# A change to a kernel

A Trainium2 kernel in raw Bass. Each change is traced through the code before it is run; then its result is given, and at the end why.

## The inputs

From the reference program:

~~~python
kernel_name = 'mk_perceiver_d1_seqx_r4_5a2f39'
~~~

The reference program's inputs, by name, type and shape:

~~~text
x: float32 [2, 256, 512]
ctx_2048: float32 [2, 4096, 512]
itok_BxS_0_1023: int32 [2, 256]
L0_xattn_W_kvc: float32 [512, 128]
L0_xattn_W_dq: float32 [512, 192]
L0_xattn_W_uq: float32 [192, 2048]
L0_xattn_W_qr: float32 [192, 1024]
L0_xattn_W_uk: float32 [128, 2048]
L0_xattn_W_kr: float32 [128, 64]
L0_xattn_W_uv: float32 [128, 2048]
L0_xattn_W_o: float32 [2048, 512]
L0_attn_Wq: float32 [512, 1024]
L0_attn_Wk: float32 [512, 512]
L0_attn_Wv: float32 [512, 512]
L0_attn_Wo: float32 [1024, 512]
L0_ffn_w_gate: float32 [1408, 512]
L0_ffn_w_up: float32 [1408, 512]
L0_ffn_w_down: float32 [512, 1408]
L0_ffn_up_reorder_index: int32 [512]
L0_ffn_down_reorder_index: int32 [1408]
~~~

## The kernel

This version passes the check below. Parts that the changes do not touch are left out, as marked.

~~~python
from contextlib import ExitStack, contextmanager
import numpy as np
import concourse.bass as bass
from concourse import mybir
F32 = mybir.dt.float32
BF16 = mybir.dt.bfloat16
I32 = mybir.dt.int32
U32 = mybir.dt.uint32
ALU = mybir.AluOpType
ACT = mybir.ActivationFunctionType
AX = mybir.AxisListType
P = 128
B, S, D = 2, 256, 512
LK = 4096
NT = B * S // P
TPB = S // P
DC = D // P
# ... lines 18 to 20 left out
WIN = LOOKBACK + 1
GQ = P // H
NG = P // GQ
GK = WIN * GQ
GN = 96
XSCALE = 1.0 / float(np.sqrt(np.float32(HD + R)))
NEG = -1e30
NH, NKV, AD = 16, 8, 64
REP = NH // NKV
SOFTCAP = 50.0
ASCALE = 256.0 ** -0.5
VW = 96
FI = 1408
FT = FI // NT
# ... lines 35 to 41 stand in the diff
        self.name, self.sem, self.step, self.n, self.base = name, sem, step, 0, 0
class Mark:
    def __init__(self, line, n, path):
        self.line, self.n, self.path = line, n, path
class Counter:
    def __init__(self, nc, es, plan):
        self.nc, self.es, self.plan = nc, es, plan
        self.new = {"K": {}, "opened": {}}
        self.lines, self.gates, self.stack, self.iters = {}, [], [], {}
        self.seen = {}
        self.eng = {"PE": nc.tensor, "ACT": nc.scalar, "DVE": nc.vector, "POOL": nc.gpsimd, "SP": nc.sync}
        self.spare = es.enter_context(nc.semaphore("s_spare"))
        for e in ("PE", "ACT", "DVE", "POOL"):
            self.line(e, 1)
    def line(self, name, step, software=False):
        assert not self.stack, "a line has to be made outside of the loops"
        ln = Line(name, self.es.enter_context(self.nc.semaphore("s_" + name)), step)
        self.lines[name] = ln
        off = 0 if software else max([k.get(name, 0) for k in self.plan["K"].values()] + [0])
        if off:
            self.nc.sync.sem_inc(ln.sem, off)
        ln.base = off
        return ln
# ... lines 65 to 67 left out
    def done(self, line, ins, *gates):
        ln = self.lines[line]
        ins.then_inc(ln.sem, ln.step)
        ln.n += ln.step
        m = Mark(ln, ln.n, self.path)
        for g in gates:
            g.opened[-1][line] = m
        return m
    def wait(self, engs, *gates):
        for e in engs.split():
            for g in gates:
                for d in range(len(g.opened) - 1, -1, -1):
                    for m in g.opened[d].values():
                        self.wait_mark(e, m)
                    if g.opened[d]:
                        break
                    if d > 0:
                        for m in self.plan["opened"].get(self.stack[d - 1][0], {}).get(g.name, {}).values():
                            self.wait_mark(e, m, prev=True)
    def wait_mark(self, eng, mark, prev=False):
        key = (eng, mark.line.name, mark.path, prev)
        if self.seen.get(key, -1) >= mark.n:
            return
        self.seen[key] = mark.n
        ln = self.lines[mark.line.name]
        v = mark.n + ln.base
        active = {x[0]: x[1] for x in self.stack}
        expr = None
        for lp in mark.path:
            k = self.plan["K"].get(lp, {}).get(mark.line.name, 0)
            if lp in active:
                if k:
                    expr = active[lp] * k if expr is None else expr + active[lp] * k
            else:
                v += (self.iters[lp] - 1) * k
        if prev:
            v -= self.plan["K"].get(mark.path[-1], {}).get(mark.line.name, 0)
        self.eng[eng].wait_ge(ln.sem, v if expr is None else expr + v)
    def hold(self, *engs):
        for e in engs:
            self.eng[e].sem_inc(self.spare, 1)
    @contextmanager
    def loop(self, name, n):
        if self.stack:
            self.hold(*self.eng)
        start = {k: ln.n for k, ln in self.lines.items()}
        with self.nc.Fori(0, n) as i:
            self.iters[name] = n
            self.stack.append((name, i))
            self.seen = {}
            for g in self.gates:
                g.opened.append({})
            yield i
            self.new["opened"][name] = {}
            for g in self.gates:
                inner = g.opened.pop()
                if inner:
                    self.new["opened"][name][g.name] = inner
                    g.opened[-1].update(inner)
            self.stack.pop()
            self.seen = {}
        ks = {}
        for k, ln in self.lines.items():
            d = ln.n - start.get(k, ln.n)
            ks[k] = d
            ln.n += d * (n - 1)
        self.new["K"][name] = ks
# ... lines 135 to 142 left out
        self.full, self.free = Gate(c, name + " full"), Gate(c, name + " free")
    def __getitem__(self, k):
        return self.t[k]
class Ring:
    def __init__(self, bufs):
        self.bufs, self.i, self.depth = bufs, 0, None
    def take(self):
        c = self.bufs[0].c
        if self.depth != c.path:
            self.depth, self.i = c.path, 0
        b = self.bufs[self.i % len(self.bufs)]
        self.i += 1
        return b
def build(nc, a, out, plan):
    with ExitStack() as es:
        c = Counter(nc, es, plan)
        T, A, V, G, SP = nc.tensor, nc.scalar, nc.vector, nc.gpsimd, nc.sync
        def sb(name, shape, dt=F32, scope=None):
            return Buf(c, name, (scope or es).enter_context(nc.sbuf_tensor(name, shape, dt)))
        banks = Ring([Buf(c, f"ps{i}", es.enter_context(nc.psum_tensor(f"ps{i}", [P, 512], F32))) for i in range(7)])
        psO = Buf(c, "psO", es.enter_context(nc.psum_tensor("psO", [P, 512], F32)))
        def dma_line(buf, software=False):
            ln = "d_" + buf.name
            if ln not in c.lines:
                c.line(ln, 16, software)
            return ln
        def load(buf, dst, src, eng="SP"):
            ln = dma_line(buf)
            h = c.eng[eng]
            with nc.allow_non_contiguous_dma(reason="strided weight or index layouts"):
                return c.done(ln, h.dma_start(dst, src), buf.full)
        wait, done = c.wait, c.done
        turn = [0]
        def evac(dst, dst_ap, bank, bank_ap, eng=None):
            if eng is None:
                eng = ("ACT", "DVE")[turn[0] % 2]
                turn[0] += 1
            wait(eng, bank.full)
            if eng == "ACT":
                ins = A.activation(dst_ap, bank_ap, ACT.Copy)
            else:
                ins = V.tensor_copy(dst_ap, bank_ap)
            return done(eng, ins, dst.full, bank.free)
        ident = sb("ident", [P, P])
        x1 = sb("x1", [P, NT * D])
        tab = sb("tab", [P, NT * P])
        half = sb("half", [P, 1])
        hN = sb("hN", [P, D])
        hT = sb("hT", [P, D])
        st = sb("st", [P, 12])
        wq = sb("wq", [P, DC * NH * AD])
# ... lines 194 to 200 stand in the diff
            done("DVE", V.bn_stats(st[:, 0:6], xin), st.full)
            wait("DVE", st.full)
            c.hold("DVE")
            done("DVE", V.bn_aggr(st[:, 6:8], st[:, 0:6]), st.full)
            wait("DVE", st.full)
            done("DVE", V.tensor_scalar(st[:, 8:9], st[:, 7:8], EPS, None, ALU.add), st.full)
            wait("POOL", st.full)
# ... lines 208 to 214 stand in the diff
            wait("PE", hN.full)
            wait("PE", ident.full)
            for k in range(DC):
                ins = T.transpose(ps[:, k * P:(k + 1) * P], hN[:, k * P:(k + 1) * P], ident[:])
            done("PE", ins, ps.full, hN.free)
            wait("ACT", hT.free)
            evac(hT, hT[:], ps, ps[:], "ACT")
        def matmuls(parts, *gates):
            for o, terms in parts:
                for n, (l, rh) in enumerate(terms):
                    ins = T.matmul(o, l, rh, start=n == 0, stop=n == len(terms) - 1)
            return done("PE", ins, *gates)
        def rope(ps, heads, cs, sn, ra, rb, dst, dst_ap):
# ... lines 228 to 235 left out
            done("DVE", V.tensor_tensor(av, xv, cs.unsqueeze(1).to_broadcast([P, heads, AD]), ALU.mult), ra.full)
            for d0, s0 in ((0, hf), (hf, 0)):
                m = done("DVE", V.tensor_tensor(bv[:, :, d0:d0 + hf], xv[:, :, s0:s0 + hf],
                                              sn[:, d0:d0 + hf].unsqueeze(1).to_broadcast([P, heads, hf]), ALU.mult), rb.full, ps.free)
            wait("POOL", ra.full)
            wait("POOL", rb.full)
            done("POOL", G.tensor_tensor(dst_ap.rearrange("p (h c d) -> p h c d", h=heads, c=2),
                                       av.unsqueeze(2).to_broadcast([P, heads, 2, AD]),
                                       bv.unsqueeze(2).to_broadcast([P, heads, 2, AD]), ALU.add), dst.full, ra.free, rb.free)
        with ExitStack() as xs:
# ... lines 246 to 273 left out
            done("DVE", V.tensor_copy(seg[:, 0:NT], segi[:]), seg.full)
            wait("DVE", seg.full)
            done("DVE", V.tensor_copy(seg[:, NT:NT + 1], seg[:, 0:1]), seg.full)
            wait("DVE", seg.full)
            done("DVE", V.tensor_scalar(beg[:], seg[:], -float(LOOKBACK), 0.0, ALU.add, ALU.max), beg.full)
            wait("DVE", beg.full)
            done("DVE", V.tensor_scalar(beg[:], beg[:], float(LK - WIN), None, ALU.min), beg.full)
            wait("DVE", beg.full)
            done("DVE", V.tensor_tensor(upos[:], seg[:, 0:NT], beg[:, 0:NT], ALU.subtract), upos.full)
            def gather(t):
# ... lines 284 to 286 left out
                done("DVE", V.tensor_tensor(idxc[:], beg[:, bass.ds(t, 1)], bstart[:, bass.ds(t, 1)], ALU.add), idxc.full)
                done("DVE", V.tensor_copy(idxr[:], beg[:, bass.ds(t, 1)]), idxr.full)
                for buf, idx, src in ((cg, idxc, a["ctx"].rearrange("b s d -> (b s) d")), (rt, idxr, a["ktab"])):
                    ln = dma_line(buf, software=True)
                    wait("POOL", buf.free)
# ... lines 292 to 303 left out
            wait("SP", wqr_hi.full)
# ... lines 305 to 307 left out
            wait("DVE", ident.full)
            done("DVE", V.tensor_copy(eg[:].rearrange("p (q h) -> p q h", h=H),
                                    ident[:].unsqueeze(2).to_broadcast([P, P, H])), eg.full)
            with ExitStack() as hs:
# ... lines 312 to 320 left out
                with c.loop("heads", H // HU) as hi:
                    for s in range(HU):
                        w = sets[s]
                        col = hi * (HU * HD) + s * HD
                        for k, src in (("uq_lo", a["W_uq"][0:QLO, bass.ds(col, HD)]),
# ... lines 326 to 329 left out
                            wait("SP", w[k].free)
# ... lines 331 to 341 left out
                        pg = banks.take()
                        wait("PE", pg.free)
# ... lines 344 to 347 left out
                        pv = banks.take()
                        wait("PE", pv.free)
# ... lines 350 to 352 left out
            for e in ("PE", "ACT", "DVE", "POOL", "SP"):
                for o in ("PE", "ACT", "DVE"):
                    c.wait_mark(e, Mark(c.lines[o], c.lines[o].n, ()))
# ... lines 356 to 374 left out
            for b_ in (kc, kr):
                zeroed = done("POOL", G.memset(b_[:, NG * GK:], 0.0), b_.full)
            for e in ("PE", "ACT", "DVE"):
                c.wait_mark(e, zeroed)
            def by_hq(buf, h0, n):
                return buf[:].rearrange("p (q h) -> p h q", h=H)[:, h0:h0 + n, :]
            with c.loop("tiles", NT) as ti:
                xin = x1[:, bass.ds(ti * D, D)]
# ... lines 383 to 387 left out
                done("DVE", V.tensor_scalar(mtmp[:, 0:GK], pat[:, GK:], uc, NEG, ALU.is_gt, ALU.mult), mtmp.full)
                done("DVE", V.tensor_scalar(mtmp[:, GK:], pat[:, GK:], uc, -float(LOOKBACK), ALU.subtract, ALU.is_lt), mtmp.full)
                wait("DVE", mtmp.full)
                m1 = done("DVE", V.scalar_tensor_tensor(mtmp[:, GK:], mtmp[:, GK:], NEG, mtmp[:, 0:GK], ALU.mult, ALU.add), mtmp.full)
                wait("DVE", mtmp.full)
                done("DVE", V.tensor_tensor(msk[:, 0:GK], mtmp[:, GK:], pat[:, 0:GK], ALU.add), msk.full, mtmp.free)
                wait("PE", cg.full)
                wait("ACT DVE", kc.free)
                for s in range(WIN // 3):
                    cb = ct.take()
                    wait("ACT DVE", cb.free)
                    for jj in range(3):
                        ps = banks.take()
                        wait("PE", ps.free)
                        for k in range(DC):
                            o = (3 * s + jj) * D + k * P
                            ins = T.transpose(ps[:, k * P:(k + 1) * P], cg[:, o:o + P], ident[:])
# ... lines 405 to 413 left out
                    src = ps[:, 0:3 * P].rearrange("p (j g q) -> p j g q", j=3, g=NG)
                    dst = kc[:, 0:NG * GK].rearrange("p (g j q) -> p j g q", g=NG, j=WIN)[:, 3 * s:3 * s + 3]
# ... lines 416 to 418 left out
                for s in range(WIN // 3):
                    ps = banks.take()
                    wait("PE", ps.free)
                    for jj in range(3):
                        ins = T.transpose(ps[:, jj * P:(jj + 1) * P], rt[:, (3 * s + jj) * P:(3 * s + jj + 1) * P], ident[:])
# ... lines 424 to 466 left out
                    done("DVE", V.tensor_tensor(kr[:, s * 3 * P:(s + 1) * 3 * P], ps[:, 0:3 * P],
                                              rtT[:, s * 3 * P:(s + 1) * 3 * P], ALU.mult), kr.full, ps.free, rtT.free)
                wait("ACT DVE", qr.free)
                wait("PE", qn.full)
                for n in range(4):
                    ps = banks.take()
                    wait("PE", ps.free)
                    for i in range(4):
                        ins = T.transpose(ps[:, i * P:(i + 1) * P], qn[:, (4 * n + i) * P:(4 * n + i + 1) * P], ident[:])
# ... lines 476 to 482 left out
                def scores(n):
# ... lines 484 to 491 left out
                    sv = ps[:, 0:4 * GN].rearrange("p (g k) -> p g k", g=4)[:, :, 0:GK]
                    pv = p[:].rearrange("p (g k) -> p g k", g=4)
# ... lines 494 to 496 left out
                    done("DVE", V.tensor_reduce(s[:, 0:4], sv, AX.X, ALU.max), s.full)
                    wait("DVE", s.full)
                    done("DVE", V.tensor_tensor(pv, sv, s[:, 0:4].unsqueeze(2).to_broadcast([P, 4, GK]), ALU.subtract), p.full, ps.free)
# ... lines 500 to 502 left out
                    done("DVE", V.tensor_reduce(s[:, 4:8], pv, AX.X, ALU.add), s.full)
# ... lines 504 to 507 left out
                    done("POOL", G.tensor_tensor(pv, pv, s[:, 8:12].unsqueeze(2).to_broadcast([P, 4, GK]), ALU.mult), p.full, s.free)
                    return p
                def values(n, p):
# ... lines 511 to 513 left out
                    for i in range(4):
                        ins = T.transpose(ps[0:GK, i * P:(i + 1) * P], p[:, i * GK:(i + 1) * GK], ident[:])
# ... lines 516 to 525 left out
                def key_rows(n):
                    ps = banks.take()
                    wait("PE", ps.free)
                    for i in range(4):
                        g = 4 * n + i
                        ins = T.transpose(ps[0:GK, i * P:(i + 1) * P], kc[:, g * GK:(g + 1) * GK], ident[:])
# ... lines 532 to 549 left out
                wait("PE", psO.free)
# ... lines 551 to 553 left out
                matmuls([(psO[:], [(ov[:, h, :], vo[:, h * D:(h + 1) * D]) for h in range(H)])], psO.full, oc.free)
                wait("DVE", psO.full)
                done("DVE", V.tensor_tensor(xin, psO[:], xin, ALU.add), x1.full, psO.free)
        for e in ("PE", "ACT", "DVE", "POOL", "SP"):
            for o in ("PE", "ACT", "DVE", "POOL", "d_cg", "d_rt"):
                c.wait_mark(e, Mark(c.lines[o], c.lines[o].n, ()))
        qwg = sb("qwg", [P, DC * FI], BF16)
        qwu = sb("qwu", [P, DC * FI], BF16)
        qwd = sb("qwd", [P, NFC * D], BF16)
        wsg = sb("wsg", [P, FI])
        wsu = sb("wsu", [P, FI])
# ... lines 565 to 611 stand in the diff
            wao = ssb("wao", [P, 8 * D])
            sn = ssb("sn", [P, NH * 2 * AD])
            kn2 = ssb("kn2", [P, NKV * P])
            sa, sbb = ssb("sa", [P, 512]), ssb("sbb", [P, 512])
            qT = ssb("qT", [P, NH * S])
            kT = ssb("kT", [P, NKV * S])
            v1 = ssb("v1", [P, TPB * NKV * VW])
            px = Ring([ssb(f"px{i}", [P, 3 * REP * P]) for i in range(2)])
            tri = ssb("tri", [P, P])
# ... lines 621 to 635 stand in the diff
            load(tri, tri[:], a["tri"])
            v1v = v1[:].rearrange("p (x w) -> p x w", w=VW)
            done("DVE", V.memset(v1v[:, :, AD:AD + 1], 1.0), v1.full)
            vz = done("DVE", V.memset(v1v[:, :, AD + 1:], 0.0), v1.full)
# ... lines 640 to 687 stand in the diff
                with c.loop("btiles", TPB) as t:
                    ti = b * TPB + t
                    xin = x1[:, bass.ds(ti * D, D)]
                    layer_norm(xin)
                    transpose_h()
                    wait("PE", hT.full)
                    for w in (wq, wk, wv):
                        wait("PE", w.full)
                    cos, sin = tab[:, bass.ds(ti * P, AD)], tab[:, bass.ds(ti * P + AD, AD)]
                    wait("POOL", sn.free)
                    for n in range(2):
                        ps = banks.take()
                        wait("PE", ps.free)
                        matmuls([(ps[:], [(hT[:, k * P:(k + 1) * P], wq[:, k * 1024 + n * 512:k * 1024 + (n + 1) * 512])
                                              for k in range(DC)])], ps.full, hT.free)
                        rope(ps, 8, cos, sin, sa, sbb, sn, sn[:, n * 1024:(n + 1) * 1024])
                    ps = banks.take()
                    wait("PE", ps.free)
                    matmuls([(ps[:], [(hT[:, k * P:(k + 1) * P], wk[:, k * 512:(k + 1) * 512]) for k in range(DC)])], ps.full, hT.free)
                    wait("DVE", ps.full)
                    wait("DVE", kn2.free)
                    kv = ps[:].rearrange("p (h d) -> p h d", h=NKV)
                    ko = kn2[:].rearrange("p (h d) -> p h d", h=NKV)
                    done("DVE", V.tensor_tensor(ko[:, :, 0:AD], kv, cos.unsqueeze(1).to_broadcast([P, NKV, AD]), ALU.mult), kn2.full)
                    for d0, s0 in ((0, AD // 2), (AD // 2, 0)):
                        done("DVE", V.tensor_tensor(ko[:, :, AD + d0:AD + d0 + AD // 2], kv[:, :, s0:s0 + AD // 2],
                                                  sin[:, d0:d0 + AD // 2].unsqueeze(1).to_broadcast([P, NKV, AD // 2]), ALU.mult), kn2.full, ps.free)
                    ps = banks.take()
                    wait("PE", ps.free)
                    matmuls([(ps[:], [(hT[:, k * P:(k + 1) * P], wv[:, k * 512:(k + 1) * 512]) for k in range(DC)])], ps.full, hT.free)
                    evac(v1, v1[:, bass.ds(t * (NKV * VW), NKV * VW)].rearrange("p (h w) -> p h w", w=VW)[:, :, 0:AD], ps,
                         ps[:].rearrange("p (h d) -> p h d", h=NKV), "ACT")
                    wait("PE", kn2.full)
                    for n in range(2):
                        ps = banks.take()
                        wait("PE", ps.free)
                        for i in range(4):
                            ins = T.transpose(ps[:, i * P:(i + 1) * P], kn2[:, (4 * n + i) * P:(4 * n + i + 1) * P], ident[:])
                        done("PE", ins, ps.full, kn2.free)
                        evac(kT, kT[:].rearrange("p (h s) -> p h s", s=S)[:, 4 * n:4 * n + 4, bass.ds(t * P, P)], ps,
                             ps[:].rearrange("p (h q) -> p h q", h=4))
                    wait("PE", sn.full)
                    for n in range(4):
                        ps = banks.take()
                        wait("PE", ps.free)
                        for i in range(4):
                            ins = T.transpose(ps[:, i * P:(i + 1) * P], sn[:, (4 * n + i) * P:(4 * n + i + 1) * P], ident[:])
# ... lines 735 to 741 stand in the diff
                wait("DVE", yn.free)
                def att_scores(kh):
                    q3 = qT[:, kh * REP * S:(kh + 1) * REP * S].rearrange("p (r q) -> p r q", r=REP)
                    p0 = banks.take()
                    wait("PE", p0.free)
                    matmuls([(p0[:], [(kT[:, kh * S:kh * S + P], qT[:, kh * REP * S:(kh + 1) * REP * S])])], p0.full, kT.free, qT.free)
                    p1 = banks.take()
                    wait("PE", p1.free)
                    matmuls([(p1[:, 0:REP * P], [(kT[:, kh * S + P:(kh + 1) * S], q3[:, :, P:S])])], p1.full, kT.free, qT.free)
# ... lines 751 to 753 left out
                    done("ACT", A.activation(x[:, 0:REP * S], p0[:], ACT.Tanh, scale=ASCALE / SOFTCAP), x.full, p0.free)
                    wait("ACT", p1.full)
                    done("ACT", A.activation(x[:, REP * S:], p1[:, 0:REP * P], ACT.Tanh, scale=ASCALE / SOFTCAP), x.full, p1.free)
                    wait("ACT", x.full)
                    done("ACT", A.activation(x[:], x[:], ACT.Exp, scale=SOFTCAP), x.full)
# ... lines 759 to 762 left out
                    for d in (d0, d1):
                        done("POOL", G.tensor_tensor(d, d, tri[:].unsqueeze(1).to_broadcast([P, REP, P]), ALU.mult), x.full)
                    return x
                def att_values(kh, x):
                    y = banks.take()
                    wait("PE", y.free)
                    wait("PE", x.full)
                    va, vb = v1[:, kh * VW:(kh + 1) * VW], v1[:, (NKV + kh) * VW:(NKV + kh + 1) * VW]
                    parts = [(y[:, r * VW:(r + 1) * VW], [(x[:, r * S:r * S + P], va)]) for r in range(REP)]
                    parts += [(y[:, (REP + r) * VW:(REP + r + 1) * VW],
                               [(x[:, r * S + P:(r + 1) * S], va), (x[:, REP * S + r * P:REP * S + (r + 1) * P], vb)])
                              for r in range(REP)]
                    matmuls(parts, y.full, x.free, v1.free)
                    rd = rden.take()
                    wait("DVE", y.full)
                    wait("DVE", rd.free)
                    yv = y[:, 0:2 * REP * VW].rearrange("p (t r w) -> p t r w", t=TPB, w=VW)
                    done("DVE", V.reciprocal(rd[:], y[:, AD:AD + (2 * REP - 1) * VW + 1:VW]), rd.full)
                    wait("DVE", rd.full)
# ... lines 782 to 792 stand in the diff
                    wait("ACT DVE", yT.free)
                    for n in range(2):
                        ps = banks.take()
                        wait("PE", ps.free)
                        for i in range(4):
                            o = qt * NH * AD + (4 * n + i) * P
                            ins = T.transpose(ps[:, i * P:(i + 1) * P], yn[:, o:o + P], ident[:])
                        done("PE", ins, ps.full, yn.free)
                        evac(yT, yT[:, n * 512:(n + 1) * 512], ps, ps[:])
                    wait("PE", psO.free)
                    wait("PE", yT.full)
                    matmuls([(psO[:], [(yT[:, k * P:(k + 1) * P], wao[:, k * D:(k + 1) * D]) for k in range(8)])], psO.full, yT.free)
                    xo = x1[:, bass.ds(b * (TPB * D) + qt * D, D)]
                    wait("DVE", psO.full)
                    done("DVE", V.tensor_tensor(xo, psO[:], xo, ALU.add), x1.full, psO.free)
# ... lines 808 to 895 stand in the diff
    f = np.float32
    half = R // 2
    inv = (1.0 / 10000.0 ** (np.arange(half, dtype=np.float64) / half)).astype(f)
    ang = (np.arange(LK, dtype=f)[:, None] * inv).astype(f)
    cos, sin = np.cos(ang), np.sin(ang)
    ktab = np.concatenate([cos, cos, -sin, sin], axis=1).astype(f)
    q = np.arange(P)
    own = np.where((np.arange(GK)[None, :] % GQ) == (q[:, None] % GQ), 0.0, NEG)
    place = np.broadcast_to(np.arange(GK) // GQ, (P, GK))
    tiles = np.minimum(np.arange(NT + 1), NT) % NT
    return {
        "eye": np.eye(P, dtype=f),
        "tri": np.triu(np.ones((P, P), f)),
        "ktab": ktab,
        "qtab": np.concatenate([ktab[:S]] * B, axis=0),
        "pat": np.concatenate([own, place], axis=1).astype(f),
        "bstart": np.broadcast_to((tiles // TPB * LK).astype(f), (P, NT + 1)).copy(),
    }
NAMES = {
# ... lines 915 to 918 left out
    "w_gate": "L0_ffn_w_gate", "w_up": "L0_ffn_w_up", "w_down": "L0_ffn_w_down",
    "d_idx": "L0_ffn_down_reorder_index",
}
def kernel(**inputs):
# ... lines 923 to 932 left out
    _, plan = program({"K": {}, "opened": {}})
    nc, _ = program(plan)
    r = run(nc, [arrays], core_ids=[0])
    return r.results[0]["out_0"]
~~~

## The check

Each version is built for the chip and then run in the instruction-level simulator with its race detector on. The run must end, and the outputs must be finite and agree with the reference within bounds. A version can fail by a data race, a semaphore race, a deadlock, NaN or inf, wrong values, a read of memory that it has not written, or a refusal by the build. The simulator fills memory that was never written with NaN and refuses most reads of bytes that still belong to an earlier tile.

## Change 1, to the kernel above

~~~diff
--- before.py
+++ after.py
@@ -35,7 +35,6 @@
 FCH = [(0, 128), (128, 128), (256, 96)]
 NFC = NT * len(FCH)
 FP8_MAX = 448.0
-FCOLS = [(0, 512), (512, 512), (1024, 384)]
 EPS = 1e-5
 class Line:
     def __init__(self, name, sem, step):
@@ -194,7 +193,7 @@
         load(ident, ident[:], a["eye"])
         load(x1, x1[:].rearrange("p (t d) -> p t d", t=NT), a["x"].rearrange("b (t p) d -> p (b t) d", p=P))
         done("POOL", G.memset(half[:], -0.5), half.full)
-        def layer_norm(xin):
+        def layer_norm(xin, st=st, hN=hN):
             wait("DVE", x1.full)
             wait("POOL", half.full)
             wait("DVE", st.free)
@@ -208,7 +207,7 @@
             done("POOL", G.tensor_tensor(st[:, 9:10], st[:, 8:9], half[:], ALU.pow), st.full)
             wait("DVE", hN.free)
             wait("DVE", st.full)
-            m = done("DVE", V.tensor_scalar(hN[:], xin, st[:, 6:7], st[:, 9:10], ALU.subtract, ALU.mult), hN.full, st.free, x1.free)
+            done("DVE", V.tensor_scalar(hN[:], xin, st[:, 6:7], st[:, 9:10], ALU.subtract, ALU.mult), hN.full, st.free, x1.free)
         def transpose_h():
             ps = banks.take()
             wait("PE", ps.free)
@@ -565,47 +564,43 @@
         wsd = sb("wsd", [P, D])
         identb = sb("identb", [P, P], BF16)
         ones = sb("ones", [P, P])
-        yq, mq = sb("yq", [P, FI]), sb("mq", [P, FI])
-        qs = sb("qs", [P, 4])
         done("DVE", V.tensor_copy(identb[:], ident[:]), identb.full)
         done("POOL", G.memset(ones[:], 1.0), ones.full)
         zeroed = done("POOL", G.memset(qwd[:], 0.0), qwd.full)
-        def quantise(src, src_ap, n, rows, dst, dst_ap, *gates):
-            wait("DVE", src.full)
-            wait("DVE", qs.free)
-            done("DVE", V.tensor_reduce(qs[0:rows, 0:1], src_ap, AX.X, ALU.max, apply_absolute_value=True), qs.full)
-            wait("DVE", qs.full)
-            done("DVE", V.reciprocal(qs[0:rows, 1:2], qs[0:rows, 0:1]), qs.full)
-            wait("DVE", qs.full)
-            done("DVE", V.tensor_scalar(qs[0:rows, 3:4], qs[0:rows, 1:2], FP8_MAX, None, ALU.mult), qs.full)
-            done("DVE", V.tensor_scalar(qs[0:rows, 2:3], qs[0:rows, 0:1], 1.0 / FP8_MAX, None, ALU.mult), qs.full)
-            y, m = yq[0:rows, 0:n], mq[0:rows, 0:n]
-            wait("ACT", yq.free)
-            wait("DVE", mq.free)
-            wait("ACT", src.full)
-            wait("ACT", qs.full)
-            done("ACT", A.activation(y, src_ap, ACT.Copy, scale=qs[0:rows, 3:4]), yq.full, src.free, qs.free)
-            wait("DVE", yq.full)
-            done("DVE", V.tensor_scalar(m.bitcast(U32), y.bitcast(U32), 0x7F800000, 0x00400000,
-                                      ALU.bitwise_and, ALU.bitwise_or), mq.full)
-            wait("DVE", mq.full)
-            done("DVE", V.tensor_scalar(m, m, 1.5 * 2.0 ** -6, 2.0 ** 20, ALU.max, ALU.mult), mq.full)
-            wait("POOL", mq.full)
-            wait("POOL", yq.full)
-            done("POOL", G.tensor_tensor(y, y, m, ALU.add), yq.full)
-            wait("DVE", yq.full)
-            wait("DVE", dst.free)
-            return done("DVE", V.tensor_tensor(dst_ap, y, m, ALU.subtract), dst.full, yq.free, mq.free, *gates)
-        def spread(scale_ap, rows, dst, dst_ap):
-            wait("DVE", dg.free)
-            wait("DVE", ident.full)
-            done("DVE", V.tensor_scalar(dg[0:rows, 0:rows], ident[0:rows, 0:rows], scale_ap, None, ALU.mult), dg.full, qs.free)
+        def quant_scale(src, src_ap, segs, y, y_ap, s):
+            rows = src_ap.shape[0]
+            sv = src_ap.rearrange("p (s n) -> p s n", s=segs)
+            yv = y_ap.rearrange("p (s n) -> p s n", s=segs)
+            top, mul, inv, sc = (s[0:rows, i * 2:i * 2 + segs] for i in range(4))
+            wait("DVE", src.full, s.free)
+            done("DVE", V.tensor_reduce(top, sv, AX.X, ALU.max, apply_absolute_value=True), s.full)
+            wait("DVE", s.full)
+            done("DVE", V.reciprocal(inv, top), s.full)
+            wait("DVE", s.full)
+            done("DVE", V.tensor_scalar(mul, inv, FP8_MAX, None, ALU.mult), s.full)
+            scaled = done("DVE", V.tensor_scalar(sc, top, 1.0 / FP8_MAX, None, ALU.mult), s.full)
+            wait("ACT", src.full, s.full, y.free)
+            for i in range(segs):
+                done("ACT", A.activation(yv[:, i], sv[:, i], ACT.Copy, scale=mul[:, i:i + 1]), y.full, src.free, s.free)
+            return sc
+        def quant_magic(y, y_ap, m, m_ap):
+            wait("DVE", y.full, m.free)
+            done("DVE", V.tensor_scalar(m_ap.bitcast(U32), y_ap.bitcast(U32), 0x7F800000, 0x00400000,
+                                        ALU.bitwise_and, ALU.bitwise_or), m.full)
+            wait("DVE", m.full)
+            done("DVE", V.tensor_scalar(m_ap, m_ap, 1.5 * 2.0 ** -6, 2.0 ** 20, ALU.max, ALU.mult), m.full)
+            wait("POOL", m.full, y.full)
+            done("POOL", G.tensor_tensor(y_ap, y_ap, m_ap, ALU.add), y.full)
+        def quant_out(y, y_ap, m, m_ap, dst, dst_ap):
+            wait("DVE", y.full, m.full, dst.free)
+            done("DVE", V.tensor_tensor(dst_ap, y_ap, m_ap, ALU.subtract), dst.full, y.free, m.free)
+        def spread(s, scale_ap, rows, dst, dst_ap, dg):
+            wait("DVE", dg.free, s.full, ident.full)
+            done("DVE", V.tensor_scalar(dg[0:rows, 0:rows], ident[0:rows, 0:rows], scale_ap, None, ALU.mult), dg.full, s.free)
             ps = banks.take()
-            wait("PE", ps.free)
-            wait("PE", dg.full)
-            wait("PE", ones.full)
+            wait("PE", ps.free, dg.full, ones.full)
             matmuls([(ps[:, 0:rows], [(ones[0:rows, :], dg[0:rows, 0:rows])])], ps.full, dg.free)
-            evac(dst, dst_ap, ps, ps[:, 0:rows])
+            evac(dst, dst_ap, ps, ps[:, 0:rows], "ACT")
         with ExitStack() as ss:
             ssb = lambda n, s, d=F32: sb(n, s, d, ss)
             wk, wv = ssb("wk", [P, DC * NKV * AD]), ssb("wv", [P, DC * NKV * AD])
@@ -621,15 +616,17 @@
             rden = Ring([ssb(f"rden{i}", [P, 2 * REP]) for i in range(2)])
             yn = ssb("yn", [P, TPB * NH * AD])
             yT = ssb("yT", [P, NH * AD])
-            wr = Ring([ssb(f"wr{i}", [P, D]) for i in range(2)])
-            wdr = ssb("wdr", [P, FI])
-            di = Ring([ssb(f"di{i}", [P, 1], I32) for i in range(3)])
+            wr = [ssb(f"wr{i}", [P, FI]) for i in range(3)]
+            wm = [ssb(f"wm{i}", [P, FI]) for i in range(2)]
+            wsc = [ssb(f"wsc{i}", [P, 8]) for i in range(3)]
+            di = [ssb(f"di{i}", [P, 1], I32) for i in range(3)]
             wb = ssb("wb", [P, FI], BF16)
-            dg = ssb("dg", [P, P])
-            for buf in (*di.bufs, wdr):
+            dgs = Ring([ssb(f"dg{i}", [P, P]) for i in range(2)])
+            for buf in di:
                 dma_line(buf)
-            for buf in wr.bufs:
-                dma_line(buf, software=True)
+            for buf in wr:
+                c.line("g_" + buf.name, 16, software=True)
+                c.line("d_" + buf.name, 16)
             load(wk, wk[:].rearrange("p (k n) -> p k n", k=DC), a["Wk"].rearrange("(k p) n -> p k n", p=P))
             load(wv, wv[:].rearrange("p (k n) -> p k n", k=DC), a["Wv"].rearrange("(k p) n -> p k n", p=P))
             load(wao, wao[:].rearrange("p (k n) -> p k n", k=8), a["Wo"].rearrange("(k p) n -> p k n", p=P))
@@ -640,48 +637,73 @@
             for e in ("PE", "ACT", "DVE"):
                 c.wait_mark(e, vz)
                 c.wait_mark(e, zeroed)
-            def quantise_weights(ti):
-                for s, (o, n) in enumerate(FCH):
-                    d = di.take()
+            NPC = TPB * (len(FCH) + 1)
+            def piece(b, p):
+                ti, s = b * TPB + p // (len(FCH) + 1), p % (len(FCH) + 1)
+                o, n = FCH[s] if s < len(FCH) else (None, P)
+                return ti, o, n, wr[p % 3], wm[p % 2], wsc[p % 3]
+            def fetch_index(b, p):
+                ti, o, n, _, _, _ = piece(b, p)
+                if o is not None:
+                    d = di[p % 3]
                     wait("SP", d.free)
+                    c.hold("SP")
                     load(d, d[0:n, :], a["d_idx"].rearrange("(n o) -> n o", o=1)[bass.ds(ti * FT + o, n), :])
-                    for src, qw, ws in ((a["w_gate"], qwg, wsg), (a["w_up"], qwu, wsu)):
-                        w = wr.take()
-                        ln = dma_line(w)
-                        wait("POOL", w.free)
-                        wait("POOL", d.full)
-                        c.hold("POOL")
-                        done(ln, G.indirect_dma_start(w[0:n, :], None, src,
-                                                      bass.IndirectOffsetOnAxis(ap=d[0:n, 0:1], axis=0)), w.full)
-                        quantise(w, w[0:n, :], D, n, wb, wb[0:n, 0:D], d.free)
-                        spread(qs[0:n, 2:3], n, ws, ws[:, bass.ds(ti * FT + o, n)])
+            def fetch(b, p):
+                ti, o, n, w, _, _ = piece(b, p)
+                if o is None:
+                    wait("SP", w.free)
+                    c.hold("SP")
+                    done("d_" + w.name, SP.dma_start(w[:], a["w_down"][bass.ds(ti * P, P), :]), w.full)
+                    return
+                d = di[p % 3]
+                wait("POOL", w.free, d.full)
+                for i, src in enumerate((a["w_gate"], a["w_up"])):
+                    c.hold("POOL")
+                    done("g_" + w.name, G.indirect_dma_start(w[0:n, i * D:(i + 1) * D], None, src,
+                                                             bass.IndirectOffsetOnAxis(ap=d[0:n, 0:1], axis=0)), w.full, d.free)
+            def piece_scale(b, p):
+                _, o, n, w, _, s = piece(b, p)
+                ap = w[:] if o is None else w[0:n, 0:2 * D]
+                quant_scale(w, ap, 1 if o is None else 2, w, ap, s)
+            def piece_magic(b, p):
+                _, o, n, w, m, _ = piece(b, p)
+                e = FI if o is None else 2 * D
+                quant_magic(w, w[0:n, 0:e], m, m[0:n, 0:e])
+            def piece_out(b, p):
+                ti, o, n, w, m, s = piece(b, p)
+                e = FI if o is None else 2 * D
+                quant_out(w, w[0:n, 0:e], m, m[0:n, 0:e], wb, wb[0:n, 0:e])
+                if o is None:
+                    spread(s, s[:, 6:7], P, wsd, wsd[:, bass.ds(ti * P, P)], dgs.take())
+                    wait("PE", wb.full, identb.full)
+                    for i in range(NT):
                         ps = banks.take()
                         wait("PE", ps.free)
-                        wait("PE", wb.full)
-                        wait("PE", identb.full)
                         pb = ps[:].bitcast(BF16)
-                        for k in range(DC):
-                            ins = T.transpose(pb[:, k * P:k * P + n], wb[0:n, k * P:(k + 1) * P], identb[0:n, 0:n])
+                        for k, (o, n) in enumerate(FCH):
+                            ins = T.transpose(pb[0:n, k * P:(k + 1) * P], wb[:, i * FT + o:i * FT + o + n], identb[:])
                         done("PE", ins, ps.full, wb.free)
-                        evac(qw, qw[:].rearrange("p (k m) -> p k m", k=DC)[:, :, bass.ds(ti * FT + o, n)], ps,
-                             pb[:, 0:DC * P].rearrange("p (k m) -> p k m", k=DC)[:, :, 0:n], "ACT")
-                wait("SP", wdr.free)
-                load(wdr, wdr[:], a["w_down"][bass.ds(ti * P, P), :])
-                quantise(wdr, wdr[:], FI, P, wb, wb[:])
-                spread(qs[:, 2:3], P, wsd, wsd[:, bass.ds(ti * P, P)])
-                for i in range(NT):
-                    ps = banks.take()
-                    wait("PE", ps.free)
-                    wait("PE", wb.full)
+                        qv = qwd[:].rearrange("p (c o) -> p c o", o=D)
+                        pv = pb[:, 0:3 * P].rearrange("p (s o) -> p s o", s=3)
+                        evac(qwd, qv[:, 3 * i:3 * i + 2, bass.ds(ti * P, P)], ps, pv[:, 0:2, :], "ACT")
+                        evac(qwd, qv[0:FCH[2][1], 3 * i + 2, bass.ds(ti * P, P)], ps, pv[0:FCH[2][1], 2, :], "ACT")
+                    return
+                for i, (qw, ws) in enumerate(((qwg, wsg), (qwu, wsu))):
+                    spread(s, s[0:n, 6 + i:7 + i], n, ws, ws[:, bass.ds(ti * FT + o, n)], dgs.take())
+                    ps = banks.take()
+                    wait("PE", ps.free, wb.full, identb.full)
                     pb = ps[:].bitcast(BF16)
-                    for s, (o, n) in enumerate(FCH):
-                        ins = T.transpose(pb[0:n, s * P:(s + 1) * P], wb[:, i * FT + o:i * FT + o + n], identb[:])
+                    for k in range(DC):
+                        ins = T.transpose(pb[:, k * P:k * P + n], wb[0:n, i * D + k * P:i * D + (k + 1) * P], identb[0:n, 0:n])
                     done("PE", ins, ps.full, wb.free)
-                    qv = qwd[:].rearrange("p (c o) -> p c o", o=D)
-                    pv = pb[:, 0:3 * P].rearrange("p (s o) -> p s o", s=3)
-                    evac(qwd, qv[:, 3 * i:3 * i + 2, bass.ds(ti * P, P)], ps, pv[:, 0:2, :], "ACT")
-                    evac(qwd, qv[0:FCH[2][1], 3 * i + 2, bass.ds(ti * P, P)], ps, pv[0:FCH[2][1], 2, :], "ACT")
+                    evac(qw, qw[:].rearrange("p (k m) -> p k m", k=DC)[:, :, bass.ds(ti * FT + o, n)], ps,
+                         pb[:, 0:DC * P].rearrange("p (k m) -> p k m", k=DC)[:, :, 0:n], "ACT")
             with c.loop("batches", B) as b:
+                for p in range(3):
+                    fetch_index(b, p)
+                fetch(b, 0)
+                fetch(b, 1)
                 wait("ACT DVE", qT.free)
                 wait("ACT DVE", kT.free)
                 wait("ACT DVE", v1.free)
@@ -735,7 +757,6 @@
                         done("PE", ins, ps.full, sn.free)
                         evac(qT, qT[:].rearrange("p (h s) -> p h s", s=S)[:, 4 * n:4 * n + 4, bass.ds(t * P, P)], ps,
                              ps[:].rearrange("p (h q) -> p h q", h=4))
-                    quantise_weights(ti)
                 wait("PE", qT.full)
                 wait("PE", kT.full)
                 wait("PE", v1.full)
@@ -782,11 +803,21 @@
                     done("DVE", V.tensor_tensor(
                         yn[:].rearrange("p (t r w) -> p t r w", t=TPB, w=AD)[:, :, kh * REP:(kh + 1) * REP, :], yv[:, :, :, 0:AD],
                         rd[:].rearrange("p (t r) -> p t r", t=TPB).unsqueeze(3).to_broadcast([P, TPB, REP, AD]), ALU.mult), yn.full, y.free, rd.free)
+                assert NPC == NKV
                 x_prev = att_scores(0)
                 for kh in range(NKV):
                     x_next = att_scores(kh + 1) if kh + 1 < NKV else None
+                    piece_scale(b, kh)
                     att_values(kh, x_prev)
+                    if kh:
+                        piece_out(b, kh - 1)
+                    piece_magic(b, kh)
+                    if kh + 2 < NPC:
+                        fetch(b, kh + 2)
+                    if kh + 3 < NPC:
+                        fetch_index(b, kh + 3)
                     x_prev = x_next
+                piece_out(b, NPC - 1)
                 wait("PE", yn.full)
                 wait("PE", wao.full)
                 for qt in range(TPB):
@@ -808,88 +839,107 @@
         for e in ("PE", "ACT", "DVE", "POOL", "SP"):
             for o in ("PE", "ACT", "DVE", "POOL"):
                 c.wait_mark(e, Mark(c.lines[o], c.lines[o].n, ()))
-        xq = sb("xq", [P, D], BF16)
-        xqT = sb("xqT", [P, D], BF16)
-        gb, ub = sb("gb", [P, FI]), sb("ub", [P, FI])
-        tq = sb("tq", [P, FI], BF16)
-        tqT = sb("tqT", [P, NFC * P], BF16)
-        sx = sb("sx", [P, 2])
-        ot = sb("ot", [P, D])
+        TU = 2
+        tiles = [dict(
+            st=sb(f"st_{u}", [P, 12]), hN=sb(f"hN_{u}", [P, D]), xq=sb(f"xq_{u}", [P, D], BF16),
+            xm=sb(f"xm_{u}", [P, D]), xs=sb(f"xs_{u}", [P, 8]), xqT=sb(f"xqT_{u}", [P, D], BF16),
+            g=[sb(f"g{i}_{u}", [P, FT]) for i in range(NT)], t=[sb(f"t{i}_{u}", [P, FT]) for i in range(NT)],
+            tops=sb(f"tops_{u}", [P, NT]), ts=sb(f"ts_{u}", [P, 4]),
+            tq=[sb(f"tq{i}_{u}", [P, FT], BF16) for i in range(NT)],
+            tqT=[sb(f"tqT{i}_{u}", [P, len(FCH) * P], BF16) for i in range(NT)],
+            ot=sb(f"ot_{u}", [P, D])) for u in range(TU)]
         c.line("d_out", 16)
-        zeroed = done("POOL", G.memset(tqT[:], 0.0), tqT.full)
+        for tile in tiles:
+            for b_ in tile["tqT"]:
+                zeroed = done("POOL", G.memset(b_[:], 0.0), b_.full)
         for e in ("ACT", "DVE"):
             c.wait_mark(e, zeroed)
         wait("DVE", x1.full)
-        with c.loop("ffn", NT) as ti:
+        def ffn(ti, w):
             xin = x1[:, bass.ds(ti * D, D)]
-            layer_norm(xin)
-            quantise(hN, hN[:], D, P, xq, xq[:])
-            wait("DVE", sx.free)
-            wait("DVE", qs.full)
-            done("DVE", V.tensor_copy(sx[:, 0:1], qs[:, 2:3]), sx.full, qs.free)
+            hN, xq, xm, xs, xqT, ts, ot = (w[k] for k in ("hN", "xq", "xm", "xs", "xqT", "ts", "ot"))
+            layer_norm(xin, w["st"], hN)
+            yield
+            quant_scale(hN, hN[:], 1, hN, hN[:], xs)
+            yield
+            quant_magic(hN, hN[:], xm, xm[:])
+            yield
+            quant_out(hN, hN[:], xm, xm[:], xq, xq[:])
             ps = banks.take()
-            wait("PE", ps.free)
-            wait("PE", xq.full)
-            wait("PE", identb.full)
+            wait("PE", ps.free, xq.full, identb.full)
             pb = ps[:].bitcast(BF16)
             for k in range(DC):
                 ins = T.transpose(pb[:, k * P:(k + 1) * P], xq[:, k * P:(k + 1) * P], identb[:])
             done("PE", ins, ps.full, xq.free)
             wait("ACT", xqT.free)
             evac(xqT, xqT[:], ps, pb[:, 0:D], "ACT")
-            wait("PE", xqT.full)
-            wait("ACT DVE", sx.full)
-            wait("ACT", gb.free)
-            wait("DVE", ub.free)
-            for o, n in FCOLS:
+            yield
+            wait("PE", xqT.full, qwg.full, qwu.full)
+            for i, (g, t) in enumerate(zip(w["g"], w["t"])):
+                o = i * FT
+                pg, pu = banks.take(), banks.take()
+                for ps, qw in ((pg, qwg), (pu, qwu)):
+                    wait("PE", ps.free)
+                    matmuls([(ps[:, 0:FT], [(xqT[:, k * P:(k + 1) * P], qw[:, k * FI + o:k * FI + o + FT]) for k in range(DC)])],
+                            ps.full, xqT.free)
+                wait("ACT", pg.full, xs.full, g.free)
+                done("ACT", A.activation(g[:], pg[:, 0:FT], ACT.Copy, scale=xs[:, 6:7]), g.full, pg.free, xs.free)
+                wait("DVE", pu.full, wsu.full, xs.full, t.free)
+                done("DVE", V.scalar_tensor_tensor(t[:], pu[:, 0:FT], xs[:, 6:7], wsu[:, o:o + FT], ALU.mult, ALU.mult),
+                     t.full, pu.free, xs.free)
+                wait("POOL", g.full, wsg.full)
+                done("POOL", G.tensor_tensor(g[:], g[:], wsg[:, o:o + FT], ALU.mult), g.full)
+            yield
+            tops = w["tops"]
+            wait("DVE", tops.free)
+            for i, (g, t) in enumerate(zip(w["g"], w["t"])):
+                wait("ACT", g.full)
+                done("ACT", A.activation(g[:], g[:], ACT.Silu), g.full)
+                wait("DVE", g.full, t.full)
+                done("DVE", V.tensor_tensor(t[:], t[:], g[:], ALU.mult), t.full, g.free)
+                wait("DVE", t.full)
+                done("DVE", V.tensor_reduce(tops[:, i:i + 1], t[:], AX.X, ALU.max, apply_absolute_value=True), tops.full)
+            yield
+            wait("DVE", tops.full, ts.free)
+            done("DVE", V.tensor_reduce(ts[:, 0:1], tops[:], AX.X, ALU.max), ts.full, tops.free)
+            wait("DVE", ts.full)
+            done("DVE", V.reciprocal(ts[:, 3:4], ts[:, 0:1]), ts.full)
+            wait("DVE", ts.full)
+            done("DVE", V.tensor_scalar(ts[:, 1:2], ts[:, 3:4], FP8_MAX, None, ALU.mult), ts.full)
+            done("DVE", V.tensor_scalar(ts[:, 2:3], ts[:, 0:1], 1.0 / FP8_MAX, None, ALU.mult), ts.full)
+            for t in w["t"]:
+                wait("ACT", ts.full, t.full)
+                done("ACT", A.activation(t[:], t[:], ACT.Copy, scale=ts[:, 1:2]), t.full, ts.free)
+            yield
+            for g, t in zip(w["g"], w["t"]):
+                quant_magic(t, t[:], g, g[:])
+            yield
+            wait("PE", identb.full)
+            for g, t, tq, tqT in zip(w["g"], w["t"], w["tq"], w["tqT"]):
+                quant_out(t, t[:], g, g[:], tq, tq[:])
                 ps = banks.take()
-                wait("PE", ps.free)
-                wait("PE", qwg.full)
-                wait("PE", qwu.full)
-                matmuls([(ps[:, 0:n], [(xqT[:, k * P:(k + 1) * P], qwg[:, k * FI + o:k * FI + o + n]) for k in range(DC)])], ps.full, xqT.free)
-                wait("ACT", ps.full)
-                done("ACT", A.activation(gb[:, o:o + n], ps[:, 0:n], ACT.Copy, scale=sx[:, 0:1]), gb.full, ps.free, sx.free)
-                ps = banks.take()
-                wait("PE", ps.free)
-                matmuls([(ps[:, 0:n], [(xqT[:, k * P:(k + 1) * P], qwu[:, k * FI + o:k * FI + o + n]) for k in range(DC)])], ps.full, xqT.free)
-                wait("DVE", ps.full)
-                wait("DVE", wsu.full)
-                done("DVE", V.scalar_tensor_tensor(ub[:, o:o + n], ps[:, 0:n], sx[:, 0:1], wsu[:, o:o + n], ALU.mult, ALU.mult), ub.full, ps.free, sx.free)
-            wait("POOL", wsg.full)
-            wait("POOL", gb.full)
-            done("POOL", G.tensor_tensor(gb[:], gb[:], wsg[:], ALU.mult), gb.full)
-            wait("ACT", gb.full)
-            done("ACT", A.activation(gb[:], gb[:], ACT.Silu), gb.full)
-            wait("DVE", gb.full)
-            wait("DVE", ub.full)
-            done("DVE", V.tensor_tensor(ub[:], ub[:], gb[:], ALU.mult), ub.full, gb.free)
-            quantise(ub, ub[:], FI, P, tq, tq[:])
-            wait("DVE", qs.full)
-            done("DVE", V.tensor_copy(sx[:, 1:2], qs[:, 2:3]), sx.full, qs.free)
-            wait("ACT", tqT.free)
-            wait("PE", tq.full)
-            for i in range(NT):
-                ps = banks.take()
-                wait("PE", ps.free)
+                wait("PE", ps.free, tq.full)
                 pb = ps[:].bitcast(BF16)
                 for s, (o, n) in enumerate(FCH):
-                    ins = T.transpose(pb[0:n, s * P:(s + 1) * P], tq[:, i * FT + o:i * FT + o + n], identb[:])
+                    ins = T.transpose(pb[0:n, s * P:(s + 1) * P], tq[:, o:o + n], identb[:])
                 done("PE", ins, ps.full, tq.free)
-                evac(tqT, tqT[:, 3 * i * P:(3 * i + 2) * P], ps, pb[:, 0:2 * P], "ACT")
-                evac(tqT, tqT[0:FCH[2][1], (3 * i + 2) * P:(3 * i + 3) * P], ps, pb[0:FCH[2][1], 2 * P:3 * P], "ACT")
-            wait("PE", psO.free)
-            wait("PE", tqT.full)
-            wait("PE", qwd.full)
-            matmuls([(psO[:], [(tqT[:, k * P:(k + 1) * P], qwd[:, k * D:(k + 1) * D]) for k in range(NFC)])], psO.full, tqT.free)
-            wait("DVE", psO.full)
-            wait("DVE", sx.full)
-            wait("DVE", wsd.full)
-            wait("DVE", ot.free)
-            done("DVE", V.scalar_tensor_tensor(ot[:], psO[:], sx[:, 1:2], wsd[:], ALU.mult, ALU.mult), ot.full, psO.free, sx.free)
-            wait("DVE", ot.full)
-            done("DVE", V.tensor_tensor(ot[:], ot[:], xin, ALU.add), ot.full)
+                wait("ACT", tqT.free)
+                evac(tqT, tqT[:, 0:2 * P], ps, pb[:, 0:2 * P], "ACT")
+                evac(tqT, tqT[0:FCH[2][1], 2 * P:3 * P], ps, pb[0:FCH[2][1], 2 * P:3 * P], "ACT")
+            yield
+            wait("PE", psO.free, qwd.full, *(x.full for x in w["tqT"]))
+            matmuls([(psO[:], [(w["tqT"][k // 3][:, k % 3 * P:(k % 3 + 1) * P], qwd[:, k * D:(k + 1) * D])
+                               for k in range(NFC)])], psO.full, *(x.free for x in w["tqT"]))
+            wait("DVE", psO.full, ts.full, wsd.full, ot.free)
+            done("DVE", V.scalar_tensor_tensor(ot[:], psO[:], ts[:, 2:3], wsd[:], ALU.mult, ALU.mult), ot.full, psO.free, ts.free)
+            wait("POOL", ot.full)
+            done("POOL", G.tensor_tensor(ot[:], ot[:], xin, ALU.add), ot.full)
             wait("SP", ot.full)
             done("d_out", SP.dma_start(out.rearrange("b s d -> (b s) d")[bass.ds(ti * P, P), :], ot[:]), ot.free)
+        with c.loop("ffn", NT // TU) as step:
+            running = [ffn(step * TU + u, tiles[u]) for u in range(TU)]
+            while running:
+                running = [f for f in running if next(f, "end") != "end"]
         c.wait_mark("SP", Mark(c.lines["d_out"], c.lines["d_out"].n, ()))
         return c.new
 def constants():
~~~

### Trace

1. Diff in order.
 - `FCOLS` dropped; `layer_norm` takes `st` and `hN` as defaults.
 - `quantise` (buffers `yq`, `mq`, `qs`) becomes `quant_scale`, `quant_magic`, `quant_out`; `spread` takes `s`, `dg` and evacuates on ACT.
 - `wr` becomes three [P, 1408] buffers, plus `wm` (2), `wsc` (3), `di` (3), `dgs` (2); each `wr` has lines `g_wr*` (software) and `d_wr*`.
 - `quantise_weights` becomes `piece`, `fetch_index`, `fetch`, `piece_scale`, `piece_magic`, `piece_out`, run inside the attention heads.
 - The ffn loop goes from 4 trips to 2, each trip running two interleaved generators over buffer sets `_0` and `_1`; output still uses the single line `d_out`.

2. Scale columns. `(s[0:rows, i * 2:i * 2 + segs] for i in range(4))` gives top 0-1, mul 2-3, inv 4-5, sc 6-7. `spread` reads `6 + i` for gathered pieces and 6 for down pieces. `inv` is waited for before `mul`, and ACT waits for `s.full` after `sc`. The reduce of [rows, segs, n] along X yields [rows, segs]. Columns agree.

3. Does the in-place activation overwrite `w` before DVE has reduced it? ACT waits `s.full`, whose DVE mark is later than the reduce. Closed. `quant_magic` waits ACT's mark through `y.full`; POOL waits DVE's `m.full`; `quant_out` waits POOL's `y.full`. Each cross-engine link has its wait.

4. Piece slots. `NPC` = 2 * 4 = 8 = `NKV`, so the assert holds. `wr` slots for p=0..7 are 0,1,2,0,1,2,0,1; pieces 3 and 7 are down. At kh=0, fetch(2) fills slot 2. At kh=1, `piece_out(b, 0)` precedes `fetch(b, 3)` into slot 0, and `wait("SP", w.free)` takes DVE's `quant_out` mark. At kh=5, fetch(7) into slot 1 follows piece_out(4). After kh=7 comes `piece_out(b, 7)`. Every piece is fetched, scaled, rounded and emitted once; `wm[p % 2]` is free since piece_out(kh-1) precedes piece_magic(kh).

5. Does `d.free` on a software line break at the first batch, its base being 0? `g_wr0` serves pieces 0 and 6, `g_wr1` pieces 1 and 4, `g_wr2` pieces 2 and 5: two gathers each of 16, so K = 64 on each. The last mark for each `di` is n = 64, and the prev wait is b*64 + 64 - 64: 0 at b=0, 64 at b=1. No value goes negative and none waits on the future.

6. Two gathers share `g_wr1` in flight. The consumer's mark is after both: 32 for piece 1, 64 for piece 4. Piece 4's gathers come only after SP has waited for 32 through `d.free` and reloaded `di1`. Only the complete total can satisfy each wait, so this sharing is sound. Down loads have their own `d_wr0` and `d_wr1`, one DMA per batch each.

7. Banks. `piece_out` takes four or five banks, each evacuated before the next reuse; ring reuse waits `ps.free`. Any wait in the straight code names an instruction already emitted, so no cycle of this kind appears. The waits at batch level before `btiles` use marks made at batch level (`w.free`, `d.free`), so subtracting K of `mark.path[-1]` is the right loop.

8. Space in the attention scope. Persistent: 31280 up to `wq`, then 48896 for `qwg` through `ones`, total 80176. Scope buffers: `wk`, `wv`, `wao` 32768; `sn`, `kn2`, `sa`, `sbb` 16384; `qT`, `kT` 24576; `v1`, `px`, `tri`, `rden` 12832; `yn`, `yT` 12288; `wr` 16896; `wm` 11264; `wsc`, `di` 108; `wb` 2816; `dgs` 1024: 130956. Total 211132 bytes; rounding small buffers up to 32 adds about 160. 208 KiB is 212992, which the Trainium skill's SBUF page gives as roughly usable. It fits by about 1.7 KB. The ffn scope adds about 51 KB to 80 KB and is far below.

9. ffn data flow. `tqT` has [P, 384] per chunk; rows 96-127 of each third block are memset by POOL, with ACT waiting `zeroed`, then PE waiting ACT. `qwd` index k maps to `tqT[k // 3]`, block k % 3, matching. `g` serves as the magic scratch after `t *= g`, guarded by `m.free`. POOL's `G.tensor_tensor(ot[:], ot[:], xin, ALU.add)` is all SBUF; it waits `ot.full`, and `x1` is covered by the barrier that includes POOL on DVE. Sound.

10. The output DMA: `done("d_out", SP.dma_start(...), ot.free)`. There are now `ot_0` and `ot_1`, one line. Per trip u=0 marks n=16 and u=1 marks n=32; K = 32, base 32. In the final stage SP waits `ot_0.full`, issues the DMA, waits `ot_1.full`, issues the second. Does SP or anything else wait for the first DMA's completion before the second issues? PE, DVE and POOL for u=1 wait on `psO`, `ts`, `ot_1` gates; `ot_1.free` prev on trip 0 is 32 + 32 - 32 = 32, already met by the base. Nothing mentions DMA 0. Both are in flight together.

11. Trip 1, u=0: DVE waits `ot.free` before rewriting `ot_0`. Value: step*32 + 16 + 32 - 32 = 48. At that point the semaphore runs from 32 to 64 by 16 increments of each DMA. It reaches 48 by any mixture, for example 8 from each, or all 16 from DMA 1. Is there any other wait on `d_out` before it? SP's only one is after the loop, and DVE's wait for 64 belongs to u=1, later. The DMA page of the Trainium skill states that completion is not FIFO per issuing engine and that two in-flight DMAs sharing a semaphore can pass such a wait early; it asks for one semaphore per in-flight slot. The earlier kernel had one `ot`, whose rewrite waited for every output so far, so only one DMA was outstanding. The new arrangement loses that property.

12. Consequence. The wait for 48 can be met by different increments, and behind it the write of `ot_0` by DVE is not ordered with DMA 0's read. The semaphore ambiguity is the root and exists at the wait itself, before the rewrite of `ot_0`. Numerically the earlier DMAs would normally be done, so values would look right. The remaining uncertainty is whether the detector treats two DMAs from SP as ordered. The closest alternative is the narrow space total, which fits. Forecast: a semaphore race on `d_out` at the second ffn trip.

Verdict before the run: it fails with a semaphore race (chance of passing: 27 in 100).

### Result

The version failed with a semaphore race.

~~~text
SemaphoreRace: DVE (I-4610) waits for semaphore $152 s_d_out >= 48, which can be met by SP (I-4641) (incremented it to 48) and also by SP (I-4702) (incremented it to 64): on hardware the wait may pass after either.
~~~

## Trying a fix

Step 11 found this fault: DVE (I-4610) is its `ot_0` wait for `s_d_out >= 48`; SP (I-4641), ending at 48, and SP (I-4702), ending at 64, are trip 0's two stores. Each `ot` buffer needs its own line, and the final wait must cover both.

~~~diff
--- before.py
+++ after.py
@@ -849,6 +849,6 @@
             tqT=[sb(f"tqT{i}_{u}", [P, len(FCH) * P], BF16) for i in range(NT)],
             ot=sb(f"ot_{u}", [P, D])) for u in range(TU)]
-        c.line("d_out", 16)
         for tile in tiles:
+            dma_line(tile["ot"])
             for b_ in tile["tqT"]:
                 zeroed = done("POOL", G.memset(b_[:], 0.0), b_.full)
@@ -936,10 +936,12 @@
             done("POOL", G.tensor_tensor(ot[:], ot[:], xin, ALU.add), ot.full)
             wait("SP", ot.full)
-            done("d_out", SP.dma_start(out.rearrange("b s d -> (b s) d")[bass.ds(ti * P, P), :], ot[:]), ot.free)
+            done(dma_line(ot), SP.dma_start(out.rearrange("b s d -> (b s) d")[bass.ds(ti * P, P), :], ot[:]), ot.free)
         with c.loop("ffn", NT // TU) as step:
             running = [ffn(step * TU + u, tiles[u]) for u in range(TU)]
             while running:
                 running = [f for f in running if next(f, "end") != "end"]
-        c.wait_mark("SP", Mark(c.lines["d_out"], c.lines["d_out"].n, ()))
+        for tile in tiles:
+            ln = c.lines[dma_line(tile["ot"])]
+            c.wait_mark("SP", Mark(ln, ln.n, ()))
         return c.new
 def constants():
~~~

Each line now has K = 16 and base 16. DVE waits for 16 in trip 0 and 32 in trip 1, and the next store on that line follows this wait through `ot.full`. SP ends by waiting for 48 on both lines. The patch adds one semaphore and no SBUF. The failed run had reached the second trip's last stage, so little unrun code remains; wrong output values are the main risk. Chance of passing: 88 in 100.

The patched version passed the check.

The pass confirms that one line per `ot` buffer closes the race, and the outputs agreed with the reference; the patched version was not run on a chip. The patch cures the fault: the two stores of a trip may still be in flight together, and no part of the change is given up. It costs one more semaphore. No other printed line shows the same slip. The per-buffer lines and the two final waits were tested only together.

## Why change 1 failed

The deciding rule is the one on the Trainium skill's DMA page: completion is not FIFO per issuing engine, so two DMAs in flight on one semaphore can pass a wait early. Among DMAs on one semaphore, an increment that the wait does not count is safe only when ordered after the wait or after the counted increments. Before the change the single `ot` ensured that, since its rewrite waited for every earlier store. On a chip DVE could overwrite `ot_0` while its DMA still reads it, so output could be wrong; not run.

The trace in hindsight. The forecast was right, by the right cause. Step 11 decided it, with step 10 showing both DMAs in flight. Step 8 is false in "31280 up to `wq`": the buffers give 31284, so its "total 80176" is 80180 and "Total 211132 bytes" is 211136, still about 1.7 KB below 212992 after rounding. The result settles step 12's doubt: for this wait the checker does not treat the completions of these two SP DMAs as ordered. Step 12's remark that earlier DMAs "would normally be done" was a guess. The patched version's matching outputs do not test it, because there each wait counts its own buffer's store.

To carry over. When a loop's one DMA buffer is split into several interleaved buffers, check whether they still share a completion semaphore, and whether a wait for one buffer's count could be met by another's DMA in flight.
